# A change to a kernel

A Trainium2 kernel in raw Bass. Each change is traced through the code before it is run; then its result is given, and at the end why.

## The inputs

From the reference program:

~~~python
kernel_name = 'mk_flamingo_gated_d1_seqx_r8_45d129'
~~~

The reference program's inputs, by name, type and shape:

~~~text
x: float32 [2, 256, 256]
ctx_512: float32 [2, 512, 64]
g_xattn: float32 [1]
g_ffn: float32 [1]
L0_xattn_Wq: float32 [2048, 256]
L0_xattn_w_kc_q: float32 [16, 128, 192]
L0_xattn_w_kc_kv: float32 [16, 128, 64]
L0_xattn_W_qr: float32 [16, 192, 64]
L0_xattn_W_kr: float32 [16, 64, 64]
L0_xattn_Wo: float32 [256, 2048]
L0_ffn_gate_w: float32 [64, 256]
L0_ffn_gu_w: float32 [64, 128, 256]
L0_ffn_dp_w: float32 [64, 256, 64]
L0_ffn_sh_gate_w: float32 [64, 256]
L0_ffn_sh_up_w: float32 [64, 256]
L0_ffn_sh_down_w: float32 [256, 64]
L0_ffn_sh_gate1_w: float32 [1, 256]
~~~

## The kernel

This version passes the check below. Parts that the changes do not touch are left out, as marked.

~~~python
from contextlib import ExitStack
import concourse.bass as bass
from concourse import mybir
from concourse.alu_op_type import AluOpType as ALU
F32 = mybir.dt.float32
F32R = mybir.dt.float32r
ACT = mybir.ActivationFunctionType
AX = mybir.AxisListType.X
P = 128
B, S, DIM = 2, 256, 256
L, DC = 512, 64
H, HK, CQ, R = 16, 128, 192, 64
E, EI, TOPK = 64, 64, 8
LN_EPS = 1e-5
TOK = B * S
NT = TOK // P
NC = DIM // P
NS = S // P
NL = L // P
HP = H // 2
QH = CQ // 2
TILES = B * 2 * NS
EP = E // 2
NP = EP + 1
W1COLS = 2 * 2 * (R + HK)
W2COLS = DC + 2 * DIM
W3COLS = 2 * (DC + DIM)
GU = NC * 2 * P
FW = GU + DIM
RING = 4
CI, CC, CS, CZ = 0, P, P + NL * DC, P + 2 * NL * DC
CONSTS = CZ + E
def gated_cross_attention_moe(nc, x, ctx, consts, gains, w_fold_r, w_fold_a, w_fold_b, gate_w, shared_gate1, w_experts, out):
    with ExitStack() as stack:
        def sb(name, shape, dt=F32):
            return stack.enter_context(nc.sbuf_tensor(name, shape, dt))
        def sem(name):
            return stack.enter_context(nc.semaphore(name))
        bank = [stack.enter_context(nc.psum_tensor(f"bank{i}", [P, 512], F32)) for i in range(8)]
        x_sb = sb("x_sb", [P, NT, DIM])
        ctx_sb = sb("ctx_sb", [P, B, NL, DC])
        con = sb("con", [P, CONSTS])
        gain_raw = sb("gain_raw", [P, 2])
        gain = sb("gain", [P, 2])
        eps = sb("eps", [P, 1])
        gate_raw = sb("gate_raw", [P, NC, E])
        gate_hl = sb("gate_hl", [P, NC, 2, E], F32R)
        g1 = sb("g1", [P, DIM])
        stats = sb("stats", [P, NT, 6])
        meanvar = sb("meanvar", [P, NT, 2])
        stdev = sb("stdev", [P, NT])
        rstd = sb("rstd", [P, NT])
        normed = sb("normed", [P, NT, DIM])
        nT_hi = sb("nT_hi", [P, NC, TOK], F32R)
        nT_lo = sb("nT_lo", [P, NC, TOK], F32R)
        kv = sb("kv", [P, B * NL, 2, DC])
        rot = sb("rot", [P, B * NL, DC])
# ... lines 58 to 68 left out
        Q = [sb(f"Q{h}", [P, TOK], F32R) for h in range(2)]
        nmax = sb("nmax", [P, TILES])
        rsum = sb("rsum", [P, TILES])
        rinv = sb("rinv", [P, TILES])
        prob = [sb(f"prob{i}", [P, L]) for i in range(4)]
        probT = [[sb(f"probT{b}{h}", [P, NL, S]) for h in range(2)] for b in range(B)]
        ctxT = sb("ctxT", [P, HP, TOK])
        x1 = sb("x1", [P, NT, DIM])
        logitT = sb("logitT", [P, TOK])
        logit = sb("logit", [P, NT, E])
        top8 = sb("top8", [P, NT, TOPK])
        cut = sb("cut", [P, NT, E])
        shifted = sb("shifted", [P, NT, E])
        chosen = sb("chosen", [P, NT, E])
        expl = sb("expl", [P, NT, E])
        picked = sb("picked", [P, NT, E])
        psumw = sb("psumw", [P, NT])
        pinv = sb("pinv", [P, NT])
        route = sb("route", [P, NT, E])
        routeT = sb("routeT", [P, TOK], F32R)
        ffn_raw = [sb(f"ffn_raw{i}", [P, FW]) for i in range(RING)]
        ffn_hi = [sb(f"ffn_hi{i}", [P, FW], F32R) for i in range(RING)]
        ffn_lo = [sb(f"ffn_lo{i}", [P, FW], F32R) for i in range(RING)]
        pick = [sb(f"pick{i}", [P, P], F32R) for i in range(RING)]
        act_g = [sb(f"act_g{i}", [P, TOK]) for i in range(2)]
        g1_prod = sb("g1_prod", [P, NT, DIM])
        shared_z = sb("shared_z", [P, NT])
        shared_e = sb("shared_e", [P, NT])
        shared_d = sb("shared_d", [P, NT])
        shared_g = sb("shared_g", [P, NT])
        gu = [sb(f"gu{i}", [P, TOK]) for i in range(2)]
        weighted = [sb(f"weighted{i}", [P, TOK]) for i in range(2)]
        in_hi = [sb(f"in_hi{i}", [P, TOK], F32R) for i in range(2)]
        in_lo = [sb(f"in_lo{i}", [P, TOK], F32R) for i in range(2)]
        outT = sb("outT", [P, NC, TOK])
        fin = sb("fin", [P, NT, DIM])
        ident = con[:, CI:CI + P]
        cos = con[:, CC:CC + NL * DC].rearrange("p (l d) -> p l d", l=NL)
        sin = con[:, CS:CS + NL * DC].rearrange("p (l d) -> p l d", l=NL)
        stacked = con[:, CZ:CZ + E]
        out_bank, t_bank = (5, 6, 7, 5), (0, 1, 6, 7)
        names = """ctx_loaded con_loaded raw_r_loaded raw_a_loaded raw_b_loaded small_loaded out_stored
            eps_set stat1 mv1 sd1 rstd1 norm1 xT1 xhi1 xlo1
            rope_part rope_done rope_twin kT_made k_hi k_lo
            rT_made rT_copied F_made F_copied A_made A_hi_made A_lo_made B_made B_copied
            q_made q_hi q_lo scored max_made exp_made inv_made normalised transposed probT_copied
            attended ctx_copied gain_made gain_done
            out_made x1_made stat2 mv2 sd2 rstd2 norm2 xT2 xhi2 xlo2
            gate_hi gate_lo logitT_made logitT_copied z_made shared_e_made shared_d_made shared_g_made logits_made logits_copied top_made cut_made shift_made chosen_made expl_made
            picked_made sum_made pinv_made route_made routeT_made routeT_hi routeT_lo
            w_hi w_lo pick_made gate_mm up_mm weight_mm silu_made gu_made weighted_made in_hi_made
            in_ready down_mm outT_copied outT_t fin_made""".split()
        s = {n: sem(n) for n in names}
        x_loaded = [sem(f"x_loaded{b}") for b in range(B)]
        ffn_loaded = [sem(f"ffn_loaded{i}") for i in range(RING)]
        block = stack.enter_context(nc.Block())
        wr_r = w_fold_r.rearrange("t p n -> p t n")
        wa_r = w_fold_a.rearrange("t p n -> p t n")
        wb_r = w_fold_b.rearrange("t p n -> p t n")
        wf_r = w_experts.rearrange("t p n -> p t n")
        def tile_of(i):
            return i // (2 * NS), i // NS % 2, i % NS
        def dyn(ap3, t):
            return ap3[:, bass.ds(t, 1), :].rearrange("p a n -> p (a n)")
        @block.sync
        def _(sp):
            def load_r(t):
                sp.dma_start(raw_r[:, :], dyn(wr_r, t)).then_inc(s["raw_r_loaded"], 16)
            def load_a(t):
                sp.dma_start(raw_a[:, :], dyn(wa_r, t)).then_inc(s["raw_a_loaded"], 16)
            def load_b(t):
                sp.dma_start(raw_b[:, :], dyn(wb_r, t)).then_inc(s["raw_b_loaded"], 16)
            load_r(0)
            load_a(0)
            for b in range(B):
                rows = slice(b * NS, (b + 1) * NS)
                sp.dma_start(x_sb[:, rows, :], x[:, rows, :]).then_inc(x_loaded[b], 16)
            sp.dma_start(con[:, :], consts).then_inc(s["con_loaded"], 16)
            sp.dma_start(ctx_sb[:, :, :, :], ctx).then_inc(s["ctx_loaded"], 16)
            load_b(0)
            sp.dma_start(gain_raw[:, :], gains).then_inc(s["small_loaded"], 16)
            sp.dma_start(gate_raw[:, :, :], gate_w).then_inc(s["small_loaded"], 16)
            sp.dma_start(g1[:, :], shared_gate1).then_inc(s["small_loaded"], 16)
            for q in range(RING):
                sp.dma_start(ffn_raw[q][:, :], dyn(wf_r, q)).then_inc(ffn_loaded[q], 16)
            with sp.Fori(1, HP) as t:
                sp.wait_ge(s["rT_made"], t)
                load_r(t)
                sp.wait_ge(s["A_made"], t)
                load_a(t)
                sp.wait_ge(s["B_made"], t)
                load_b(t)
            with sp.Fori(0, (NP - 1 - RING) // RING) as u:
                for j in range(RING):
                    sp.wait_ge(s["w_lo"], u * RING + j + 1)
                    sp.dma_start(ffn_raw[j][:, :], dyn(wf_r, u * RING + j + RING)).then_inc(ffn_loaded[j], 16)
            for q in range(NP - 1 - (NP - 1) % RING, NP):
                sp.wait_ge(s["w_lo"], q - RING + 1)
                sp.dma_start(ffn_raw[q % RING][:, :], wf_r[:, q, :]).then_inc(ffn_loaded[q % RING], 16)
            for tt in range(NT):
                sp.wait_ge(s["fin_made"], tt + 1)
                sp.dma_start(out[:, tt, :], fin[:, tt, :]).then_inc(s["out_stored"], 16)
            sp.wait_ge(s["out_stored"], 16 * NT)
        @block.gpsimd
        def _(pool):
            def split_lo(slot, q):
                pool.wait_ge(s["w_hi"], q + 1)
                nc.gpsimd.tensor_tensor(ffn_lo[slot][:, :], ffn_raw[slot][:, :], ffn_hi[slot][:, :].bitcast(F32),
                                        ALU.subtract).then_inc(s["w_lo"], 1)
            half = DC // 2
            add, mult, tt_ = ALU.add, ALU.mult, nc.gpsimd.tensor_tensor
            pool.wait_ge(s["con_loaded"], 16)
            pool.wait_ge(s["ctx_loaded"], 16)
            for b in range(B):
                rows = slice(b * NL, (b + 1) * NL)
                tt_(rot[:, rows, 0:half], ctx_sb[:, b, :, half:DC], sin[:, :, 0:half], mult).then_inc(s["rope_part"], 1)
                tt_(rot[:, rows, half:DC], ctx_sb[:, b, :, 0:half], sin[:, :, half:DC], mult).then_inc(s["rope_part"], 1)
                tt_(turned[:, rows, :], ctx_sb[:, b, :, :], cos, mult).then_inc(s["rope_part"], 1)
                pool.wait_ge(s["rope_part"], 3 * b + 3)
                tt_(kv[:, rows, 0, :], turned[:, rows, :], rot[:, rows, :], add).then_inc(s["rope_done"], 1)
# ... lines 189 to 194 left out
            for q in range(2):
                split_lo(q, q)
            with pool.Fori(0, (NP - 1) // RING - 1) as u:
                for j in range(RING):
                    split_lo((2 + j) % RING, u * RING + j + 2)
            for q in range(NP - 1 - RING + 2, NP):
                split_lo(q % RING, q)
        @block.scalar
        def _(act):
            def copy(dst, src, done):
                nc.scalar.activation(dst, src, ACT.Copy).then_inc(s[done], 1)
            for b in range(B):
                rows = slice(b * NS, (b + 1) * NS)
                act.wait_ge(s["mv1"], (b + 1) * NS)
                nc.scalar.activation(stdev[:, rows], meanvar[:, rows, 1], ACT.Sqrt,
                                     bias=eps[:, 0:1]).then_inc(s["sd1"], 1)
            def fold_hi(t):
                act.wait_ge(s["A_made"], t + 1)
                copy(A_hi[:, :, :], bank[6][:, 0:NC * P].rearrange("p (c n) -> p c n", c=NC), "A_hi_made")
            def split_nT_hi(tt, b, made, done):
                act.wait_ge(s[made], tt + 1)
                copy(nT_hi[:, :, tt * P:(tt + 1) * P], bank[b][:, 0:NC * P].rearrange("p (c n) -> p c n", c=NC), done)
            def K_split_hi(b):
                act.wait_ge(s["kT_made"], b + 1)
                copy(K_hi[:, b, :], bank[2 * b][:, :], "k_hi")
            def q_hi(t, h):
                act.wait_ge(s["q_made"], t + 1)
                copy(Q[h][0:DC, :], bank[5][DC * h:DC * h + DC, :], "q_hi")
            fold_hi(0)
# ... lines 224 to 228 left out
            def exponentials(t, i):
                act.wait_ge(s["max_made"], t * TILES + i + 1)
                nc.scalar.activation(prob[i % 4][:, :], bank[i % 2][:, :], ACT.Exp, bias=nmax[:, i:i + 1],
                                     accum_out=rsum[:, i:i + 1]).then_inc(s["exp_made"], 1)
            def copy_probT(t, i):
                b, h, sc = tile_of(i)
                act.wait_ge(s["transposed"], t * TILES + i + 1)
                copy(probT[b][h][:, :, sc * P:(sc + 1) * P], bank[2 + i % 2][:, :].rearrange("p (l n) -> p l n", l=NL),
                     "probT_copied")
            def copy_ctx(t, b):
                act.wait_ge(s["attended"], t * B + b + 1)
                copy(dyn(ctxT[:, :, b * S:(b + 1) * S], t), bank[4][:, 0:S], "ctx_copied")
            def first_weights_hi(q):
                act.wait_ge(ffn_loaded[q], 16)
                copy(ffn_hi[q][:, :], ffn_raw[q][:, :], "w_hi")
            def make_pick(slot, q):
                src = stacked[:, bass.ds((q - 1) * 2, 2)]
                nc.scalar.activation(pick[slot][:, :].rearrange("p (e n) -> p e n", e=2),
                                     src.unsqueeze(2).to_broadcast([P, 2, EI]), ACT.Copy).then_inc(s["pick_made"], 1)
            def pair(t, first, last):
                for i in range(TILES):
                    if i == 0:
# ... lines 251 to 253 left out
                    if first and i == 3:
                        act.wait_ge(s["small_loaded"], 48)
                        copy(gate_hl[:, :, 0, :], gate_raw[:, :, :], "gate_hi")
                        nc.scalar.activation(gain[:, :], gain_raw[:, :], ACT.Tanh).then_inc(s["gain_done"], 1)
# ... lines 258 to 264 left out
                    if i >= 2:
                        copy_probT(t, i - 2)
                    elif not first:
                        copy_probT(t - 1, TILES + i - 2)
                    if not first and i in (1, 5):
                        copy_ctx(t - 1, i // 4)
                    if not last:
                        if i == 3:
                            fold_hi(t + 1)
            pair(0, True, False)
            with act.Fori(1, HP - 1) as t:
                pair(t, False, False)
            pair(HP - 1, False, True)
            copy_ctx(HP - 1, 0)
            copy_probT(HP - 1, TILES - 2)
            copy_probT(HP - 1, TILES - 1)
            act.preload_act_table(ACT.Sqrt)
            def copy_logitT(b):
                cols = slice(b * S, (b + 1) * S)
                act.wait_ge(s["logitT_made"], b + 1)
                copy(logitT[:, cols], bank[4][:, cols], "logitT_copied")
            for b in range(B):
                rows = slice(b * NS, (b + 1) * NS)
                act.wait_ge(s["mv2"], (b + 1) * NS)
                nc.scalar.activation(stdev[:, rows], meanvar[:, rows, 1], ACT.Sqrt,
                                     bias=eps[:, 0:1]).then_inc(s["sd2"], 1)
# ... lines 291 to 293 left out
                    split_nT_hi(tt, t_bank[tt], "xT2", "xhi2")
                if b == 0:
                    copy_ctx(HP - 1, 1)
                    first_weights_hi(3)
            copy_logitT(1)
            act.preload_act_table(ACT.Exp)
            act.wait_ge(s["z_made"], NT)
            nc.scalar.activation(shared_e[:, :], shared_z[:, :], ACT.Exp, scale=-1.0).then_inc(s["shared_e_made"], 1)
            act.wait_ge(s["shift_made"], B)
            nc.scalar.activation(expl[:, :, :], shifted[:, :, :], ACT.Exp).then_inc(s["expl_made"], 1)
            act.preload_act_table(ACT.Silu)
            def silu(j, q, first=False):
                act.wait_ge(s["gate_mm"], q + 1)
                if not first:
                    act.wait_ge(s["gu_made"], q - 1)
                nc.scalar.activation(act_g[j % 2][:, :], bank[j % 2][:, :], ACT.Silu).then_inc(s["silu_made"], 1)
            silu(0, 0, first=True)
            act.wait_ge(s["routeT_made"], 1)
            copy(routeT[0:E, :], bank[5][0:E, :], "routeT_hi")
            def step(j, q, ahead=True):
                silu(j, q)
                if ahead:
                    act.wait_ge(s["down_mm"], q - 1)
                    slot = (j + 2) % RING
                    act.wait_ge(ffn_loaded[slot], ((j + 2) // RING) * 16 + (q - j) * (16 // RING) + 16)
                    copy(ffn_hi[slot][:, :], ffn_raw[slot][:, :], "w_hi")
                    make_pick(slot, q + 2)
            silu(1, 1, first=True)
            make_pick(3, 3)
            for j in range(2, RING):
                step(j, j)
            step(RING, RING)
            with act.Fori(1, (NP - 1) // RING - 1) as u:
                for j in range(1, RING + 1):
                    step(j, u * RING + j)
            for q in range(NP - RING, NP):
                step(q, q, ahead=q + 2 < NP)
            for c in range(NC):
                act.wait_ge(s["down_mm"], NP)
                if c == 0:
                    copy(outT[:, c, :], bank[6 + c][:, :], "outT_copied")
        @block.vector
        def _(dve):
            v = nc.vector
            def hold(name, n):
                dve.wait_ge(s[name], n)
            v.memset(eps[:, :], LN_EPS).then_inc(s["eps_set"], 1)
            def copy_rT(t):
                hold("rT_made", t + 1)
                v.tensor_copy(rT[:, :], bank[6][:, 0:HK]).then_inc(s["rT_copied"], 1)
            def copy_F(t):
                hold("F_made", t + 1)
                v.tensor_copy(foldF[:, 0, :], bank[6][:, 0:DC]).then_inc(s["F_copied"], 1)
                v.tensor_copy(foldF[:, 1, :], bank[7][:, 0:DC]).then_inc(s["F_copied"], 1)
            def copy_B(t):
                hold("B_made", t + 1)
                v.tensor_copy(dyn(Bout, t), bank[7][:, DIM:2 * DIM]).then_inc(s["B_copied"], 1)
            def fold_lo(t):
                hold("A_hi_made", t + 1)
                v.tensor_tensor(A_lo[:, :, :], bank[6][:, 0:NC * P].rearrange("p (c n) -> p c n", c=NC),
                                A_hi[:, :, :].bitcast(F32), ALU.subtract).then_inc(s["A_lo_made"], 1)
            def q_lo(t, h):
                hold("q_hi", 2 * t + h + 1)
                v.tensor_tensor(Q[h][DC:P, :], bank[5][DC * h:DC * h + DC, :], Q[h][0:DC, :].bitcast(F32),
                                ALU.subtract).then_inc(s["q_lo"], 1)
            def split_nT_lo(tt, b, hi, done):
                hold(hi, tt + 1)
                v.tensor_tensor(nT_lo[:, :, tt * P:(tt + 1) * P],
                                bank[b][:, 0:NC * P].rearrange("p (c n) -> p c n", c=NC),
                                nT_hi[:, :, tt * P:(tt + 1) * P].bitcast(F32), ALU.subtract).then_inc(s[done], 1)
            def K_split_lo(b):
                hold("k_hi", b + 1)
                v.tensor_tensor(K_lo[:, b, :], bank[2 * b][:, :], K_hi[:, b, :].bitcast(F32),
                                ALU.subtract).then_inc(s["k_lo"], 1)
            def variances(src, b, k):
                tiles = range(b * NS, (b + 1) * NS)
                for tt in tiles:
                    v.bn_stats(stats[:, tt, :], src[:, tt, :]).then_inc(s[f"stat{k}"], 1)
                for tt in tiles:
                    hold(f"stat{k}", tt + 1)
                    v.bn_aggr(meanvar[:, tt, :], stats[:, tt, :]).then_inc(s[f"mv{k}"], 1)
            def normed_rows(src, b, k):
                rows = slice(b * NS, (b + 1) * NS)
                hold(f"sd{k}", b + 1)
                v.reciprocal(rstd[:, rows], stdev[:, rows]).then_inc(s[f"rstd{k}"], 1)
                hold(f"rstd{k}", b + 1)
                for tt in range(b * NS, (b + 1) * NS):
                    v.tensor_scalar(normed[:, tt, :], src[:, tt, :], meanvar[:, tt, 0:1], rstd[:, tt:tt + 1],
                                    ALU.subtract, ALU.mult).then_inc(s[f"norm{k}"], 1)
            copy_rT(0)
            dve.wait_ge(x_loaded[0], 16)
            variances(x_sb, 0, 1)
            copy_F(0)
            dve.wait_ge(x_loaded[1], 16)
            variances(x_sb, 1, 1)
            normed_rows(x_sb, 0, 1)
# ... lines 390 to 400 left out
            def row_max(t, i):
                hold("scored", t * TILES + i + 1)
                v.tensor_reduce(nmax[:, i:i + 1], bank[i % 2][:, :], AX, ALU.max, negate=True).then_inc(s["max_made"], 1)
            def invert(t, i):
                hold("exp_made", t * TILES + i + 1)
                v.reciprocal(rinv[:, i:i + 1], rsum[:, i:i + 1]).then_inc(s["inv_made"], 1)
            def normalise(t, i):
                hold("inv_made", t * TILES + i + 1)
                v.tensor_scalar(prob[i % 4][:, :], prob[i % 4][:, :], rinv[:, i:i + 1], None,
                                ALU.mult).then_inc(s["normalised"], 1)
            def pair(t, first, last):
                for i in range(TILES):
                    row_max(t, i)
# ... lines 414 to 433 left out
            pair(0, True, False)
            with dve.Fori(1, HP - 1) as t:
                pair(t, False, False)
            pair(HP - 1, False, True)
            normalise(HP - 1, TILES - 1)
            hold("gain_done", 1)
            for b in range(B):
                for tt in range(b * NS, (b + 1) * NS):
                    hold("out_made", tt + 1)
                    v.scalar_tensor_tensor(out=x1[:, tt, :], in0=bank[out_bank[tt]][:, 0:DIM], scalar=gain[:, 0:1],
                                           in1=x_sb[:, tt, :], op0=ALU.mult, op1=ALU.add).then_inc(s["x1_made"], 1)
                hold("x1_made", (b + 1) * NS)
                variances(x1, b, 2)
                normed_rows(x1, b, 2)
                for tt in range(b * NS, (b + 1) * NS):
                    hold("norm2", tt + 1)
                    v.scalar_tensor_tensor(out=g1_prod[:, tt, :], in0=normed[:, tt, :], scalar=1.0, in1=g1[:, :],
                                           op0=ALU.mult, op1=ALU.mult,
                                           accum_out=shared_z[:, tt:tt + 1]).then_inc(s["z_made"], 1)
                for tt in range(b * NS, (b + 1) * NS):
                    split_nT_lo(tt, t_bank[tt], "xhi2", "xlo2")
            for b in range(B):
# ... lines 456 to 463 left out
                hold("top_made", (b + 1) * NS)
                v.tensor_tensor(shifted[:, rows, :], logit[:, rows, :], top8[:, rows, 0:1].to_broadcast([P, NS, E]),
                                ALU.subtract).then_inc(s["shift_made"], 1)
                for tt in tiles:
                    v.match_replace(cut[:, tt, :], top8[:, tt, :], logit[:, tt, :], -3.0e38).then_inc(s["cut_made"], 1)
            hold("shared_e_made", 1)
            v.tensor_scalar(shared_d[:, :], shared_e[:, :], 1.0, None, ALU.add).then_inc(s["shared_d_made"], 1)
            hold("shared_d_made", 1)
            v.reciprocal(shared_g[:, :], shared_d[:, :]).then_inc(s["shared_g_made"], 1)
            hold("cut_made", NT)
            v.tensor_tensor(chosen[:, :, :], cut[:, :, :], logit[:, :, :], ALU.not_equal).then_inc(s["chosen_made"], 1)
            hold("chosen_made", 1)
            hold("expl_made", 1)
            v.tensor_tensor(picked[:, :, :], expl[:, :, :], chosen[:, :, :], ALU.mult).then_inc(s["picked_made"], 1)
            hold("picked_made", 1)
            v.tensor_reduce(psumw[:, :], picked[:, :, :], AX, ALU.add).then_inc(s["sum_made"], 1)
            hold("sum_made", 1)
            v.reciprocal(pinv[:, :], psumw[:, :]).then_inc(s["pinv_made"], 1)
            hold("pinv_made", 1)
            v.tensor_tensor(route[:, :, :], picked[:, :, :], pinv[:, :].unsqueeze(2).to_broadcast([P, NT, E]),
                            ALU.mult).then_inc(s["route_made"], 1)
            def inner(j, q, first=False, shared=False):
                hold("silu_made", q + 1)
                hold("up_mm", q + 1)
                v.tensor_tensor(gu[j % 2][:, :], act_g[j % 2][:, :], bank[2 + j % 2][:, :],
                                ALU.mult).then_inc(s["gu_made"], 1)
                hold("gu_made", q + 1)
                if shared:
                    hold("routeT_hi", 1)
                    v.tensor_tensor(routeT[E:2 * E, :], bank[5][0:E, :], routeT[0:E, :].bitcast(F32),
                                    ALU.subtract).then_inc(s["routeT_lo"], 1)
                hold("weight_mm", q + 1)
                v.tensor_tensor(weighted[j % 2][:, :], gu[j % 2][:, :], bank[4 + j % 2][:, :],
                                ALU.mult).then_inc(s["weighted_made"], 1)
                if not first:
                    hold("down_mm", q - 1)
                hold("weighted_made", q + 1)
                v.tensor_copy(in_hi[j % 2][:, :], weighted[j % 2][:, :]).then_inc(s["in_hi_made"], 1)
                hold("in_hi_made", q + 1)
                v.tensor_tensor(in_lo[j % 2][:, :], weighted[j % 2][:, :], in_hi[j % 2][:, :].bitcast(F32),
                                ALU.subtract).then_inc(s["in_ready"], 1)
            inner(0, 0, first=True, shared=True)
            inner(1, 1, first=True)
            for q in range(2, RING + 1):
                inner(q, q)
            with dve.Fori(1, (NP - 1) // RING) as u:
                for j in range(1, RING + 1):
                    inner(j, u * RING + j)
            hold("down_mm", NP)
            v.tensor_copy(outT[:, 1, :], bank[7][:, :]).then_inc(s["outT_copied"], 1)
            for tt in range(NT):
                hold("outT_t", tt + 1)
                v.scalar_tensor_tensor(out=fin[:, tt, :], in0=bank[tt][:, 0:DIM], scalar=gain[:, 1:2],
                                       in1=x1[:, tt, :], op0=ALU.mult, op1=ALU.add).then_inc(s["fin_made"], 1)
        @block.tensor
        def _(pe):
            mm = nc.tensor.matmul
            def hold(name, n):
                pe.wait_ge(s[name], n)
            def fold_r(t):
                hold("raw_r_loaded", t * 16 + 16)
                for c in range(2):
                    for h in range(2):
                        at = (2 * h + c) * (R + HK)
                        last = mm(bank[6][R * h:R * h + R, 0:HK], raw_r[:, at:at + R], raw_r[:, at + R:at + R + HK],
                                  start=(c == 0), stop=(c == 1))
                last.then_inc(s["rT_made"], 1)
            def fold_f(t):
                hold("rT_copied", t + 1)
                hold("raw_a_loaded", t * 16 + 16)
                for h in range(2):
                    last = mm(bank[6 + h][:, 0:DC], rT[R * h:R * h + R, :], raw_a[R * h:R * h + R, 0:DC],
                              start=True, stop=True)
                last.then_inc(s["F_made"], 1)
            def fold_a(t):
                hold("F_copied", 2 * t + 2)
                for h in range(2):
                    for c in range(NC):
                        at = DC + h * DIM + c * P
                        last = mm(bank[6][:, c * P + h * DC:c * P + (h + 1) * DC], raw_a[:, at:at + P],
                                  foldF[:, h, :], start=True, stop=True)
                last.then_inc(s["A_made"], 1)
            def fold_b(t, last_copied=True):
                hold("raw_b_loaded", t * 16 + 16)
                if last_copied:
                    hold("B_copied", t)
                for h in range(2):
                    at = h * (DC + DIM)
                    last = mm(bank[7][DC * h:DC * h + DC, DIM:2 * DIM], raw_b[:, at:at + DC],
                              raw_b[:, at + DC:at + DC + DIM], start=True, stop=True)
                last.then_inc(s["B_made"], 1)
            parts = [(A_hi, nT_hi, c) for c in range(NC)] + [(A_hi, nT_lo, c) for c in range(NC)] \
                + [(A_lo, nT_hi, c) for c in range(NC)]
            def queries(t, which):
                if which == 0:
                    hold("A_hi_made", t + 1)
                    hold("A_lo_made", t + 1)
                for n in range(3 * which, 3 * which + 3):
                    w, y, c = parts[n]
                    last = mm(bank[5][:, :], w[:, c, :], y[:, c, :], start=(n == 0), stop=(n == 5))
                if which:
                    last.then_inc(s["q_made"], 1)
            def transpose_normed(tt, b, norm, done):
                hold(norm, tt + 1)
                for c in range(NC):
                    last = nc.tensor.transpose(bank[b][:, c * P:(c + 1) * P], normed[:, tt, c * P:(c + 1) * P], ident)
                last.then_inc(s[done], 1)
            def transpose_keys(b):
                hold("rope_done", 2 * b + 1)
                if b == 0:
                    hold("rope_twin", 1)
                for c in range(NL):
                    last = nc.tensor.transpose(bank[2 * b][:, c * P:(c + 1) * P],
                                               kv[:, b * NL + c, :, :].rearrange("p a d -> p (a d)"), ident)
                last.then_inc(s["kT_made"], 1)
# ... lines 579 to 591 left out
            def scores(t, i):
                b, h, sc = tile_of(i)
                if b == 0 and sc == 0:
                    hold("q_lo", 2 * t + h + 1)
                rows = slice(b * S + sc * P, b * S + (sc + 1) * P)
                mm(bank[i % 2][:, :], Q[h][:, rows], K_hi[:, b, :], start=True, stop=False)
                mm(bank[i % 2][:, :], Q[h][:, rows], K_lo[:, b, :], start=False, stop=True).then_inc(s["scored"], 1)
            def transposes(t, i, free=True):
                if free:
                    hold("probT_copied", t * TILES + i - 1)
                hold("normalised", t * TILES + i + 1)
                for c in range(NL):
                    last = nc.tensor.transpose(bank[2 + i % 2][:, c * P:(c + 1) * P], prob[i % 4][:, c * P:(c + 1) * P],
                                               ident)
                last.then_inc(s["transposed"], 1)
            def attend(t, b, chunks, free=True):
                if chunks[0] == 0:
                    hold("probT_copied", t * TILES + (b + 1) * 2 * NS)
                    if free:
                        hold("ctx_copied", t * B + b)
                for c in chunks:
                    for h in range(2):
                        last = mm(bank[4][DC * h:DC * h + DC, 0:S], kv[:, b * NL + c, 0, :], probT[b][h][:, c, :],
                                  start=(c == 0), stop=(c == NL - 1))
                if chunks[-1] == NL - 1:
                    last.then_inc(s["attended"], 1)
            first_half, second_half = range(NL // 2), range(NL // 2, NL)
            def project(tt, pairs):
                hold("B_copied", pairs[-1] + 1)
                hold("ctx_copied", pairs[-1] * B + tt // NS + 1)
                if tt == 3:
                    hold("x1_made", 1)
                if tt == 0:
                    hold("q_lo", 2 * HP)
                for p in pairs:
                    last = mm(bank[out_bank[tt]][:, 0:DIM], ctxT[:, p, tt * P:(tt + 1) * P], Bout[:, p, :],
                              start=(p == 0), stop=(p == HP - 1))
                if p == HP - 1:
                    last.then_inc(s["out_made"], 1)
            def pair(t, first, last):
                for i in range(TILES):
                    if not first or i >= 2:
# ... lines 634 to 674 left out
            project(3, (HP - 1,))
            def parts_of(dst, hi, lo, b=None):
                cols = slice(0, TOK) if b is None else slice(b * S, (b + 1) * S)
                n = 0
                for c in range(NC):
                    for w, y in ((hi(c), nT_hi), (hi(c), nT_lo), (lo(c), nT_hi)):
                        last = mm(dst[:, cols], w, y[:, c, cols], start=(n == 0), stop=(n == 3 * NC - 1))
                        n += 1
                return last
            def logits_transposed(b):
                cols = slice(b * S, (b + 1) * S)
                n = 0
                for c in range(NC):
                    for y in (nT_hi, nT_lo):
                        last = mm(bank[4][:, cols], gate_hl[:, c, :, :].rearrange("p a e -> p (a e)"), y[:, c, cols],
                                  start=(n == 0), stop=(n == 2 * NC - 1))
                        n += 1
                last.then_inc(s["logitT_made"], 1)
            def gate_or_up(j, q, k, b=None):
                slot = j % RING
                return parts_of(bank[2 * k + j % 2],
                                lambda c: ffn_hi[slot][:, (2 * c + k) * P:(2 * c + k + 1) * P],
                                lambda c: ffn_lo[slot][:, (2 * c + k) * P:(2 * c + k + 1) * P], b)
            def gate_up(j, q):
                hold("w_lo", q + 1)
                for k, (made, used) in enumerate((("gate_mm", "silu_made"), ("up_mm", "gu_made"))):
                    hold(used, q - 1)
                    gate_or_up(j, q, k).then_inc(s[made], 1)
            def weight(j, q, free=True):
                hold("pick_made", q)
                if free:
                    hold("weighted_made", q - 1)
                mm(bank[4 + j % 2][:, :], pick[j % RING][:, :], routeT[:, :], start=True,
                   stop=True).then_inc(s["weight_mm"], 1)
            def down(j, q, first=False, last_pair=False):
                hold("in_ready", q + 1)
                slot = j % RING
                for c in range(NC):
                    rows = slice(GU + c * P, GU + (c + 1) * P)
                    for n, (w, y) in enumerate(((ffn_hi, in_hi), (ffn_hi, in_lo), (ffn_lo, in_hi))):
                        last = mm(bank[6 + c][:, :], w[slot][:, rows], y[j % 2][:, :], start=(first and n == 0),
                                  stop=(last_pair and n == 2), skip_group_check=True)
                last.then_inc(s["down_mm"], 1)
            def logits_back(b):
                hold("logitT_copied", b + 1)
                if b:
                    hold("logits_copied", b)
                for tt in range(b * NS, (b + 1) * NS):
                    last = mm(bank[5][:, tt * E:(tt + 1) * E], logitT[:, tt * P:(tt + 1) * P], stacked,
                              start=True, stop=True)
                last.then_inc(s["logits_made"], 1)
            hold("gate_lo", 1)
# ... lines 727 to 729 left out
            for q in range(2):
                hold("w_lo", q + 1)
                gate_or_up(q, q, 0, 0)
                gate_or_up(q, q, 1, 0)
            hold("x1_made", NT)
            logits_back(0)
            for tt in range(NS, NT):
                transpose_normed(tt, t_bank[tt], "norm2", "xT2")
            hold("xlo2", NT)
            logits_transposed(1)
            gate_or_up(0, 0, 0, 1).then_inc(s["gate_mm"], 1)
            logits_back(1)
            gate_or_up(0, 0, 1, 1).then_inc(s["up_mm"], 1)
            gate_or_up(1, 1, 0, 1).then_inc(s["gate_mm"], 1)
            gate_or_up(1, 1, 1, 1).then_inc(s["up_mm"], 1)
            hold("shared_g_made", 1)
            for tt in range(NT):
                last = mm(bank[4][:, tt * P:(tt + 1) * P], shared_g[:, tt:tt + 1].to_broadcast([P, P]), ident,
                          start=True, stop=True)
            last.then_inc(s["weight_mm"], 1)
            for tt in range(NT):
                hold("route_made", 1)
                last = nc.tensor.transpose(bank[5][0:E, tt * P:(tt + 1) * P], route[:, tt, :], ident)
            last.then_inc(s["routeT_made"], 1)
            gate_up(2, 2)
            hold("routeT_lo", 1)
            weight(1, 1, free=False)
            down(0, 0, first=True)
            down(1, 1)
            weight(2, 2, free=False)
            for q in range(3, RING + 1):
                gate_up(q, q)
                weight(q, q)
                down(q - 1, q - 1)
            with pe.Fori(1, (NP - 1) // RING) as u:
                for j in range(1, RING + 1):
                    gate_up(j, u * RING + j)
                    weight(j, u * RING + j)
                    down(j - 1, u * RING + j - 1)
            down(NP - 1, NP - 1, last_pair=True)
            hold("outT_copied", 2)
            hold("in_ready", NP)
            for tt in range(NT):
                for c in range(NC):
                    last = nc.tensor.transpose(bank[tt][:, c * P:(c + 1) * P], outT[:, c, tt * P:(tt + 1) * P], ident)
                last.then_inc(s["outT_t"], 1)
def kernel(x, ctx_512, g_xattn, g_ffn, L0_xattn_Wq, L0_xattn_w_kc_q, L0_xattn_w_kc_kv, L0_xattn_W_qr, L0_xattn_W_kr,
           L0_xattn_Wo, L0_ffn_gate_w, L0_ffn_gu_w, L0_ffn_dp_w, L0_ffn_sh_gate_w, L0_ffn_sh_up_w, L0_ffn_sh_down_w,
           L0_ffn_sh_gate1_w):
    import numpy as np
    import concourse.bacc as bacc
    from concourse.bass_utils import run_bass_kernel_spmd
    (x, ctx_512, g_xattn, g_ffn, Wq, kcq, kckv, Wqr, Wkr, Wo, gate, gu, dp, shg, shu, shd, shg1) = [
        np.asarray(a) for a in (x, ctx_512, g_xattn, g_ffn, L0_xattn_Wq, L0_xattn_w_kc_q, L0_xattn_w_kc_kv,
                                L0_xattn_W_qr, L0_xattn_W_kr, L0_xattn_Wo, L0_ffn_gate_w, L0_ffn_gu_w, L0_ffn_dp_w,
                                L0_ffn_sh_gate_w, L0_ffn_sh_up_w, L0_ffn_sh_down_w, L0_ffn_sh_gate1_w)]
    f32 = np.float32
    freq = f32(1.0) / f32(10000.0) ** (np.arange(0, DC, 2, dtype=f32) / f32(DC))
    angle = np.arange(L, dtype=f32)[:, None] * freq[None, :]
    cos = np.repeat(np.cos(angle), 2, axis=-1)
    sin = np.repeat(np.sin(angle), 2, axis=-1)
    sin = np.concatenate([-sin[:, :DC // 2], sin[:, DC // 2:]], axis=-1)
    rows = lambda a: a.reshape(NL, P, DC).transpose(1, 0, 2).reshape(P, NL * DC)
    consts = np.concatenate([np.eye(P, dtype=f32), rows(cos), rows(sin),
                             np.concatenate([np.eye(E, dtype=f32)] * 2)], axis=1).astype(f32)
    x_in = x.reshape(NT, P, DIM).transpose(1, 0, 2)
    ctx_in = ctx_512.reshape(B, NL, P, DC).transpose(2, 0, 1, 3)
    gains = np.broadcast_to(np.concatenate([g_xattn, g_ffn])[None, :], (P, 2))
    fq = np.concatenate([Wqr, kcq.transpose(0, 2, 1)], axis=2)
    fq = fq.reshape(HP, 2, 2, QH, R + HK).transpose(0, 3, 1, 2, 4).reshape(HP, QH, W1COLS)
# ... lines 800 to 804 left out
    g1_in = np.broadcast_to(shg1, (P, DIM))
    gu_sh = np.zeros((2, 2, EI, DIM), f32)
    gu_sh[0, 0], gu_sh[1, 0] = shg, shu
    gu_all = gu.reshape(EP, 2, 2, EI, DIM).transpose(0, 2, 1, 3, 4)
    gu_all = np.concatenate([gu_sh[None], gu_all]).reshape(NP, 2, P, NC, P).transpose(0, 4, 3, 1, 2)
    dp_sh = np.zeros((2, EI, DIM), f32)
    dp_sh[0] = shd.T
    dp_all = np.concatenate([dp_sh[None], dp.transpose(0, 2, 1).reshape(EP, 2, EI, DIM)]).reshape(NP, P, DIM)
    experts = np.concatenate([gu_all.reshape(NP, P, GU), dp_all], axis=2)
    arrays = {"x": x_in, "ctx": ctx_in, "consts": consts, "gains": gains, "w_fold_r": fq, "w_fold_a": fa, "w_fold_b": fb,
              "gate_w": gate_in, "shared_gate1": g1_in, "w_experts": experts}
    nc = bacc.Bacc("TRN2", target_bir_lowering=False, num_devices=1)
    ins, args = {}, []
    for name, a in arrays.items():
        a = np.ascontiguousarray(a)
        ins[f"in_{name}"] = a
        args.append(nc.dram_tensor(f"in_{name}", a.shape, mybir.dt.from_np(a.dtype), kind="ExternalInput").ap())
    out = nc.dram_tensor("result", (TOK, DIM), F32, kind="ExternalOutput").ap()
    gated_cross_attention_moe(nc, *args, out.rearrange("(t p) c -> p t c", p=P))
    r = run_bass_kernel_spmd(nc, [ins], core_ids=[0])
    return r.results[0]["result"].reshape(B, S, DIM)
~~~

## The check

Each version is built for the chip and then run in the instruction-level simulator with its race detector on. The run must end, and the outputs must be finite and agree with the reference within bounds. A version can fail by a data race, a semaphore race, a deadlock, NaN or inf, wrong values, a read of memory that it has not written, or a refusal by the build. The simulator fills memory that was never written with NaN and refuses most reads of bytes that still belong to an earlier tile.

## Change 1, to the kernel above

~~~diff
--- before.py
+++ after.py
@@ -30,7 +30,7 @@
 RING = 4
 CI, CC, CS, CZ = 0, P, P + NL * DC, P + 2 * NL * DC
 CONSTS = CZ + E
-def gated_cross_attention_moe(nc, x, ctx, consts, gains, w_fold_r, w_fold_a, w_fold_b, gate_w, shared_gate1, w_experts, out):
+def gated_cross_attention_moe(nc, x, ctx, consts, gains, w_fold_r, w_fold_a, w_fold_b, gate_w, shared_gate1, w_experts, routed, out):
     with ExitStack() as stack:
         def sb(name, shape, dt=F32):
             return stack.enter_context(nc.sbuf_tensor(name, shape, dt))
@@ -86,10 +86,12 @@
         pinv = sb("pinv", [P, NT])
         route = sb("route", [P, NT, E])
         routeT = sb("routeT", [P, TOK], F32R)
+        routeT_full = sb("routeT_full", [E, TOK])
         ffn_raw = [sb(f"ffn_raw{i}", [P, FW]) for i in range(RING)]
         ffn_hi = [sb(f"ffn_hi{i}", [P, FW], F32R) for i in range(RING)]
         ffn_lo = [sb(f"ffn_lo{i}", [P, FW], F32R) for i in range(RING)]
         pick = [sb(f"pick{i}", [P, P], F32R) for i in range(RING)]
+        w_rows = [sb(f"w_rows{i}", [P, TOK]) for i in range(RING)]
         act_g = [sb(f"act_g{i}", [P, TOK]) for i in range(2)]
         g1_prod = sb("g1_prod", [P, NT, DIM])
         shared_z = sb("shared_z", [P, NT])
@@ -115,11 +117,12 @@
             attended ctx_copied gain_made gain_done
             out_made x1_made stat2 mv2 sd2 rstd2 norm2 xT2 xhi2 xlo2
             gate_hi gate_lo logitT_made logitT_copied z_made shared_e_made shared_d_made shared_g_made logits_made logits_copied top_made cut_made shift_made chosen_made expl_made
-            picked_made sum_made pinv_made route_made routeT_made routeT_hi routeT_lo
+            picked_made sum_made pinv_made route_made routeT_made routeT_hi routeT_lo routeT_full_made routed_stored
             w_hi w_lo pick_made gate_mm up_mm weight_mm silu_made gu_made weighted_made in_hi_made
             in_ready down_mm outT_copied outT_t fin_made""".split()
         s = {n: sem(n) for n in names}
         x_loaded = [sem(f"x_loaded{b}") for b in range(B)]
+        w_rows_loaded = [sem(f"w_rows_loaded{i}") for i in range(RING)]
         ffn_loaded = [sem(f"ffn_loaded{i}") for i in range(RING)]
         block = stack.enter_context(nc.Block())
         wr_r = w_fold_r.rearrange("t p n -> p t n")
@@ -158,13 +161,34 @@
                 load_a(t)
                 sp.wait_ge(s["B_made"], t)
                 load_b(t)
-            with sp.Fori(0, (NP - 1 - RING) // RING) as u:
+            def load_ffn(slot, q):
+                sp.wait_ge(s["w_lo"], q - RING + 1)
+                sp.dma_start(ffn_raw[slot][:, :], dyn(wf_r, q)).then_inc(ffn_loaded[slot], 16)
+            def load_w_rows(slot, q, free=True):
+                if free:
+                    sp.wait_ge(s["weighted_made"], q - RING + 1)
+                for e in range(2):
+                    sp.dma_start(w_rows[slot][e * EI:(e + 1) * EI, :],
+                                 routed[bass.ds((q - 1) * 2 + e, 1), :].to_broadcast([EI, TOK]))\
+                        .then_inc(w_rows_loaded[slot], 16)
+            for q in range(RING, 2 * RING):
+                load_ffn(q % RING, q)
+            sp.wait_ge(s["routeT_full_made"], 1)
+            sp.dma_start(routed, routeT_full[:, :]).then_inc(s["routed_stored"], 16)
+            sp.wait_ge(s["routed_stored"], 16)
+            for q in range(RING + 1, 2 * RING + 1):
+                load_w_rows(q % RING, q, free=False)
+            for q in range(2 * RING, 2 * RING + 2):
+                load_ffn(q % RING, q)
+            looped = (NP - 2 * RING - 2) // RING
+            with sp.Fori(0, looped) as u:
                 for j in range(RING):
-                    sp.wait_ge(s["w_lo"], u * RING + j + 1)
-                    sp.dma_start(ffn_raw[j][:, :], dyn(wf_r, u * RING + j + RING)).then_inc(ffn_loaded[j], 16)
-            for q in range(NP - 1 - (NP - 1) % RING, NP):
-                sp.wait_ge(s["w_lo"], q - RING + 1)
-                sp.dma_start(ffn_raw[q % RING][:, :], wf_r[:, q, :]).then_inc(ffn_loaded[q % RING], 16)
+                    load_ffn((j + 2) % RING, u * RING + j + 2 * RING + 2)
+                    load_w_rows((j + 1) % RING, u * RING + j + 2 * RING + 1)
+            for q in range((looped + 2) * RING + 2, NP):
+                load_ffn(q % RING, q)
+                load_w_rows((q - 1) % RING, q - 1)
+            load_w_rows((NP - 1) % RING, NP - 1)
             for tt in range(NT):
                 sp.wait_ge(s["fin_made"], tt + 1)
                 sp.dma_start(out[:, tt, :], fin[:, tt, :]).then_inc(s["out_stored"], 16)
@@ -309,19 +333,22 @@
                 nc.scalar.activation(act_g[j % 2][:, :], bank[j % 2][:, :], ACT.Silu).then_inc(s["silu_made"], 1)
             silu(0, 0, first=True)
             act.wait_ge(s["routeT_made"], 1)
-            copy(routeT[0:E, :], bank[5][0:E, :], "routeT_hi")
-            def step(j, q, ahead=True):
+            copy(routeT[0:E, :], bank[7][0:E, :], "routeT_hi")
+            def step(j, q, ahead=True, pick_ahead=False):
                 silu(j, q)
                 if ahead:
                     act.wait_ge(s["down_mm"], q - 1)
                     slot = (j + 2) % RING
                     act.wait_ge(ffn_loaded[slot], ((j + 2) // RING) * 16 + (q - j) * (16 // RING) + 16)
                     copy(ffn_hi[slot][:, :], ffn_raw[slot][:, :], "w_hi")
-                    make_pick(slot, q + 2)
+                    if pick_ahead:
+                        make_pick(slot, q + 2)
             silu(1, 1, first=True)
+            act.wait_ge(s["routeT_lo"], 1)
+            copy(routeT_full[:, :], bank[7][0:E, :], "routeT_full_made")
             make_pick(3, 3)
             for j in range(2, RING):
-                step(j, j)
+                step(j, j, pick_ahead=j + 2 <= RING)
             step(RING, RING)
             with act.Fori(1, (NP - 1) // RING - 1) as u:
                 for j in range(1, RING + 1):
@@ -482,7 +509,7 @@
             hold("pinv_made", 1)
             v.tensor_tensor(route[:, :, :], picked[:, :, :], pinv[:, :].unsqueeze(2).to_broadcast([P, NT, E]),
                             ALU.mult).then_inc(s["route_made"], 1)
-            def inner(j, q, first=False, shared=False):
+            def inner(j, q, first=False, shared=False, loads=None):
                 hold("silu_made", q + 1)
                 hold("up_mm", q + 1)
                 v.tensor_tensor(gu[j % 2][:, :], act_g[j % 2][:, :], bank[2 + j % 2][:, :],
@@ -490,11 +517,14 @@
                 hold("gu_made", q + 1)
                 if shared:
                     hold("routeT_hi", 1)
-                    v.tensor_tensor(routeT[E:2 * E, :], bank[5][0:E, :], routeT[0:E, :].bitcast(F32),
+                    v.tensor_tensor(routeT[E:2 * E, :], bank[7][0:E, :], routeT[0:E, :].bitcast(F32),
                                     ALU.subtract).then_inc(s["routeT_lo"], 1)
-                hold("weight_mm", q + 1)
-                v.tensor_tensor(weighted[j % 2][:, :], gu[j % 2][:, :], bank[4 + j % 2][:, :],
-                                ALU.mult).then_inc(s["weighted_made"], 1)
+                if loads is None:
+                    hold("weight_mm", q + 1)
+                else:
+                    dve.wait_ge(w_rows_loaded[j % RING], 32 * loads)
+                v.tensor_tensor(weighted[j % 2][:, :], gu[j % 2][:, :],
+                                bank[4 + j % 2][:, :] if loads is None else w_rows[j % RING][:, :], ALU.mult).then_inc(s["weighted_made"], 1)
                 if not first:
                     hold("down_mm", q - 1)
                 hold("weighted_made", q + 1)
@@ -508,7 +538,7 @@
                 inner(q, q)
             with dve.Fori(1, (NP - 1) // RING) as u:
                 for j in range(1, RING + 1):
-                    inner(j, u * RING + j)
+                    inner(j, u * RING + j, loads=u)
             hold("down_mm", NP)
             v.tensor_copy(outT[:, 1, :], bank[7][:, :]).then_inc(s["outT_copied"], 1)
             for tt in range(NT):
@@ -749,11 +779,12 @@
             last.then_inc(s["weight_mm"], 1)
             for tt in range(NT):
                 hold("route_made", 1)
-                last = nc.tensor.transpose(bank[5][0:E, tt * P:(tt + 1) * P], route[:, tt, :], ident)
+                last = nc.tensor.transpose(bank[7][0:E, tt * P:(tt + 1) * P], route[:, tt, :], ident)
             last.then_inc(s["routeT_made"], 1)
             gate_up(2, 2)
             hold("routeT_lo", 1)
             weight(1, 1, free=False)
+            hold("routeT_full_made", 1)
             down(0, 0, first=True)
             down(1, 1)
             weight(2, 2, free=False)
@@ -764,7 +795,6 @@
             with pe.Fori(1, (NP - 1) // RING) as u:
                 for j in range(1, RING + 1):
                     gate_up(j, u * RING + j)
-                    weight(j, u * RING + j)
                     down(j - 1, u * RING + j - 1)
             down(NP - 1, NP - 1, last_pair=True)
             hold("outT_copied", 2)
@@ -820,6 +850,7 @@
         ins[f"in_{name}"] = a
         args.append(nc.dram_tensor(f"in_{name}", a.shape, mybir.dt.from_np(a.dtype), kind="ExternalInput").ap())
     out = nc.dram_tensor("result", (TOK, DIM), F32, kind="ExternalOutput").ap()
-    gated_cross_attention_moe(nc, *args, out.rearrange("(t p) c -> p t c", p=P))
+    routed = nc.dram_tensor("routed", (E, TOK), F32, kind="Internal").ap()
+    gated_cross_attention_moe(nc, *args, routed, out.rearrange("(t p) c -> p t c", p=P))
     r = run_bass_kernel_spmd(nc, [ins], core_ids=[0])
     return r.results[0]["result"].reshape(B, S, DIM)
~~~

### Trace

1. The hunks in order.
 - The signature gains `routed`.
 - New buffers are `routeT_full` [64, 512] and `w_rows[0..3]` [128, 512].
 - New semaphores are `routeT_full_made`, `routed_stored` and `w_rows_loaded[0..3]`.
 - The expert-load section of `sp` is rewritten. It stores `routed` to DRAM and loads `w_rows` from it.
 - In ACT, the routing copy reads bank 7, a second copy fills `routeT_full`, and `make_pick` runs ahead only for pairs up to 4.
 - In DVE, `inner` reads bank 7 for the residual. From q=5 on it multiplies by `w_rows` instead of bank 4/5.
 - In PE, the routing transposes go to bank 7, `down(0)` is preceded by a hold, and `weight` leaves the loop.
 - The host declares an Internal DRAM tensor (64, 512).

2. Space. Growth is 2 KiB plus 4 × 2 KiB per partition. The printed buffers come to about 160 KiB. Lines 58 to 68 are left out, so no exact total can be formed. The unprinted names that appear in use (`raw_r`, `raw_a`, `raw_b`, `A_hi`, `K_hi`, `Bout` and so on) are of a few KiB each by their use. About 208 KiB is usable by the Trainium skill's SBUF page, so the sum does not look close.

3. Expert loads: is each pair loaded once, into the right slot? NP=33 and RING=4. Slots 0 to 3 are filled early. Then q=4..7 are loaded with `w_lo` ≥ 1..4, and q=8, 9 with `w_lo` ≥ 5, 6. `looped` = 23 // 4 = 5, so u=0..4. At u=0, j=0 the load is q=10, slot 2; at u=2, j=1 it is q=19, slot 3; at u=4, j=3 it is q=29, slot 1. Each slot equals q % 4. The tail starts at (5+2)*4+2 = 30 and runs 30, 31, 32. Every pair comes once, and `w_lo` ≥ q-3 means the subtraction of q-4 has read the raw slot. That subtraction itself followed `w_hi`. The increments per `ffn_loaded` slot are as before, so ACT's thresholds still match.

4. Weight-row loads. The first four are q=5..8, slots 1, 2, 3, 0, with no wait because the slots are fresh. The loop gives q=9..28 with slot (j+1)%4: q=9 in slot 1, q=18 in slot 2, q=28 in slot 0. The tail gives 29, 30, 31, and then 32. DVE's loop runs u=1..7, j=1..4, so q=5..32, reading slot j%4. At u=1, j=1 it reads slot 1 and waits 32; at u=4, j=2 (q=18) it reads slot 2 and waits 128; at u=7, j=4 (q=32) it reads slot 0 and waits 224. Slot 0 receives q=8, 12, ..., 32, seven loads of two DMAs each, which is 224. The counts agree.

5. Two DMAs share one slot semaphore. Can a partial mixture satisfy a wait? The Trainium skill's DMA page warns that increments of two DMAs in flight can fill a count early. Here the wait asks for the full total of both halves. The next load into the slot is issued only after `sp.wait_ge(s["weighted_made"], q - RING + 1)`. For q=9 that is 6, so `inner(5)` has multiplied, and it had already waited for 32. No later increment can be in flight during a wait. The same wait closes the overwrite of `w_rows` while DVE reads it.

6. DRAM round trip. `sp` waits `routeT_full_made`, stores, then waits `routed_stored` ≥ 16 before any row load. The full count means the data has landed, so reading `routed` afterwards is ordered. Row (q-1)*2+e goes to partitions e*64 to e*64+63. The old `pick` used `stacked[:, bass.ds((q - 1) * 2, 2)]` repeated 64 times per expert, which is the same mapping. For q=32 the rows are 62 and 63, in bounds. The source repeats a row and the destination names each element once, which is legal for a DMA.

7. Who wrote bank 7 before the routing transposes? Earlier users are `out_bank[2]`, closed by `hold("x1_made", NT)`, and normed tile 3, closed by `hold("xlo2", NT)`, both earlier on PE. The transposes write partitions 0 to 63, all 512 columns. ACT reads them after `routeT_made`, and DVE reads after `routeT_hi`, so those two reads do not coincide. ACT's second read follows `act.wait_ge(s["routeT_lo"], 1)`, so again it does not meet DVE.

8. Can `down(0)` overwrite bank 7 while ACT reads it? Its c=1 matmul has start=True on bank 7. PE holds `routeT_lo` and then `routeT_full_made`, so both readers have finished. The start flag clears the bits and overwrites all 512 columns, and later pairs accumulate. Meanwhile `gate_up(2,2)` touches banks 0 and 2 and `weight(1,1)` touches bank 5, neither being bank 7. Bank 5's logits were consumed before `route` existed, and `routeT_lo` follows `route`.

9. Does the new hold form a cycle? `routeT_full_made` needs `silu(1)` (`gate_mm` 2, issued before the transposes) and `routeT_lo`. That needs `inner(0)` up to its residual: `silu_made` 1, `up_mm` 1 and `routeT_hi`, none of which depends on `down`. `gate_up(2,2)` needs `silu_made` 1, `gu_made` 1 and `w_lo` 3, all available. PE therefore proceeds. `sp` waits there having already issued ffn up to 7, while ACT first asks for ffn 8 in step 6.

10. Does the interleaving in `sp` stall? Row load 9 waits on `inner(5)`. That needs ffn 5, loaded, and rows 5, loaded without any wait. By then ffn up to 10 is issued. In general row q waits on pair q-4 while ffn q+1 is already issued, so `inner(q-4)` lacks nothing. At the end, row 32 waits `weighted_made` 29 with every expert loaded.

11. Picks and `weight`. Remaining `weight` calls are q=1..4, needing `pick_made` up to 4. `make_pick(3,3)` and `step(2)` with pick 4 are printed; picks 1 and 2 lie in left-out, unchanged lines. `step(3)` and later make none. `weight_mm` reaches 5, and `inner(4)` waits for 5. From q=5 nothing waits on it.

12. What ordering went away with `weight` in the loop? `weight_mm` q+1 used to imply `in_ready` q-1, protecting `weighted[j%2]` against the residual of q-2. Now `gate_up(q)` follows `down(q-2)`, which held `in_ready` q-1, and DVE waits `up_mm` q+1. That path still closes it. `gu`, `act_g` and `in_hi` keep their own waits.

13. Legality. The new multiply has two SBUF fp32 inputs, both starting at partition 0, hence the same quadrant. ACT reads PSUM and writes SBUF. Arithmetic on loop variables (`32 * loads`, `(q - 1) * 2 + e`) has the forms already used by `2 * t + h + 1` and by `make_pick`. The row broadcast along dim 0 is the least familiar form.

14. Weighing. No failing place was met. The riskiest new access is `down(0)` starting over bank 7 after its reuse, closed by `hold("routeT_full_made", 1)`. Next is the `w_rows` ring, closed by the `weighted_made` wait. The routed values are the full fp32 transposes in place of a hi/lo sum, so accuracy should not fall. The forecast is a pass, with residual doubt about the broadcast source and the unseen lines.

Verdict before the run: it passes the check (chance of passing: 87 in 100).

### Result

The version passed the check.

## Why change 1 passed

A near version failed with a data race:

~~~text
PsumBankConflict: PSUM bank conflict (core 0): DVE READ(bank5) and the earlier Activation READ(bank5) both use PSUM bank 5, partitions 0-31, and nothing orders them: the earlier instruction is Activation instruction #197 and engine DVE is only synchronized with Activation instructions through #196.
Prior Instruction I-539 : ACT Activation out=[dt.float32@routeT_full_set:[[512, 64], [1, 512]]] in=[dt.float32@bank5_set:[[512, 64], [1, 512]], 0, 1, 0] func=ActivationFunctionType.Copy  update:S[routeT_full_made]++1
[cut]
~~~

From that version to this one:

~~~diff
--- before.py
+++ after.py
@@ -334,6 +334,5 @@
             silu(0, 0, first=True)
             act.wait_ge(s["routeT_made"], 1)
-            copy(routeT[0:E, :], bank[5][0:E, :], "routeT_hi")
-            copy(routeT_full[:, :], bank[5][0:E, :], "routeT_full_made")
+            copy(routeT[0:E, :], bank[7][0:E, :], "routeT_hi")
             def step(j, q, ahead=True, pick_ahead=False):
                 silu(j, q)
@@ -346,4 +345,6 @@
                         make_pick(slot, q + 2)
             silu(1, 1, first=True)
+            act.wait_ge(s["routeT_lo"], 1)
+            copy(routeT_full[:, :], bank[7][0:E, :], "routeT_full_made")
             make_pick(3, 3)
             for j in range(2, RING):
@@ -517,5 +518,5 @@
                 if shared:
                     hold("routeT_hi", 1)
-                    v.tensor_tensor(routeT[E:2 * E, :], bank[5][0:E, :], routeT[0:E, :].bitcast(F32),
+                    v.tensor_tensor(routeT[E:2 * E, :], bank[7][0:E, :], routeT[0:E, :].bitcast(F32),
                                     ALU.subtract).then_inc(s["routeT_lo"], 1)
                 if loads is None:
@@ -779,9 +780,10 @@
             for tt in range(NT):
                 hold("route_made", 1)
-                last = nc.tensor.transpose(bank[5][0:E, tt * P:(tt + 1) * P], route[:, tt, :], ident)
+                last = nc.tensor.transpose(bank[7][0:E, tt * P:(tt + 1) * P], route[:, tt, :], ident)
             last.then_inc(s["routeT_made"], 1)
             gate_up(2, 2)
             hold("routeT_lo", 1)
             weight(1, 1, free=False)
+            hold("routeT_full_made", 1)
             down(0, 0, first=True)
             down(1, 1)
~~~

The easiest place to break is the second ACT read of the transposed routing. ACT reads `bank[7][0:E, :]` twice, for `routeT` and then for `routeT_full`; DVE reads the same bytes between them, for the residual in `inner`. The Trainium skill's PSUM page says that two engines on one bank and quadrant collide even when both only read, and the message applies the same rule.

In the near version both ACT copies stood together. DVE's `hold("routeT_hi", 1)` covers only the first, so the residual could meet the second. The message prints the `routeT_full` copy, Activation #197, and says DVE is synchronized only through #196. It does not print the DVE instruction; likely it is the residual subtract.

Here `act.wait_ge(s["routeT_lo"], 1)` puts the second copy after that subtract. The later copy would have met `weight(1, 1, free=False)`, which writes bank 5 right after `routeT_lo`; so the transposes moved to bank 7. Bank 7's next writer is `down(0, 0, first=True)`, and `hold("routeT_full_made", 1)` before it keeps it off until the copy is done. No cycle arises: the copy needs only `silu(1, 1, first=True)` and the residual, neither of which waits on `down`.

The trace in hindsight. The forecast was right. Steps 7 and 8 decided it: ACT's second read of bank 7, against DVE's read, and the write after them are closed by the lines that separate the near version from this one; ACT's first read is closed by `hold("routeT_hi", 1)`, which both versions have.

Step 7 is false in one list, "Earlier users are `out_bank[2]`": `fold_f` and `fold_b` also write bank 7. Its holds come later on PE than these folds, so the finding stands. The slot, wait and row counts recount correctly, 224 for slot 0 included.

Step 8's remark that the bank 5 logits were consumed, and step 11's picks 1 and 2, rested on left-out lines. The pass settles for the simulator the doubt about the broadcast source; it settles nothing about the chip.

To carry over. When a change adds a second reader of a PSUM bank and quadrant on another engine, check that the two reads are ordered with each other, and that the next matmul into that bank and quadrant waits for the last of them.
